# A change to a kernel

A Trainium2 kernel in raw Bass. Each change is traced through the code before it is run; then its result is given, and at the end why.

## The inputs

From the reference program:

~~~python
kernel_name = 'mk_macaron_d2_jaxref_r8_463be0'
~~~

The reference program's inputs, by name, type and shape:

~~~text
L0_attn_x: float32 [1, 1024, 512]
L0_attn_bv_q: float32 [4, 128]
L0_attn_bv_k: float32 [4, 128]
L0_attn_bv_v: float32 [4, 128]
L0_ffn_Wq: float32 [64, 512]
L0_ffn_Wr: float32 [48, 64]
L0_ffn_aux_keys: float32 [128, 64]
L0_ffn_aux_values: float32 [128, 512]
L0_ffn_Wvd: float32 [32, 512]
L0_ffn_Wvu: float32 [512, 32]
L0_ffn_Wu1: float32 [128, 512]
L0_ffn_bu1: float32 [128]
L0_ffn_Wu2: float32 [1, 128]
L0_ffn_bu2: float32 [1]
L0_ffn_gate_w1: float32 []
L0_ffn_gate_bias: float32 []
L0_ffn_log_rel: float32 [128]
L1_attn_wq: float32 [512, 512]
L1_attn_wk: float32 [512, 512]
L1_attn_wv: float32 [512, 512]
L1_attn_wo: float32 [512, 512]
L1_ffn_gate_w: float32 [8, 512]
L1_ffn_w1: float32 [8, 800, 512]
L1_ffn_w2: float32 [8, 512, 800]
L1_ffn_w3: float32 [8, 800, 512]
~~~

## The kernel

This version passes the check below. Parts that the changes do not touch are left out, as marked.

~~~python
from contextlib import ExitStack
import numpy as np
import concourse.bass as bass
from concourse import mybir
ALU = mybir.AluOpType
ACT = mybir.ActivationFunctionType
AX = mybir.AxisListType
F32 = mybir.dt.float32
BF16 = mybir.dt.bfloat16
U32 = mybir.dt.uint32
P = 128
T, D = 1024, 512
NT = T // P
C = D // P
HT_ = T // 2
BOT, RDIM, NSLOT, VB = 64, 48, 128, 32
NH0 = 4
NH1, HD1 = 32, 16
GH = 4
NG = NH1 // GH
SLOTS = 6
KS = SLOTS * HD1
VC = HD1 + 1
HP = HD1 // 2
QRING = 4
NE, FF, TOPK = 8, 800, 2
SR = 32
NSTR = P // SR
NSTEP = -(-((T * TOPK + NE * (SR - 1)) // SR) // NSTR)
NBLK = NSTEP * NSTR
FH = FF // 2
# ... lines 32 to 35 left out
HOLE = -3.0e38
PSUM_F = 512
def macaron_program(nc, A, out, stages=6):
    ctx = ExitStack()
    with ctx:
# ... lines 41 to 69 left out
        STAT = sb("STAT", [P, NT, 6])
        MV = sb("MV", [P, NT, 2])
# ... lines 72 to 81 left out
        MK = sb("MK", [BOT + 1, 2 * NSLOT])
# ... lines 83 to 86 left out
        ARENA_F = 36000
        arena = sb("arena", [P, ARENA_F])
        def carve(first=0):
            at = [first]
# ... lines 91 to 104 left out
        PS = ctx.enter_context(nc.psum_tensor("PS", [P, 8, PSUM_F], F32))
# ... lines 106 to 108 left out
        stage_end = sem("stage_end")
# ... lines 110 to 116 left out
        def S(name):
            if name not in sems:
                sems[name] = sem(name)
            return sems[name]
        counts = {"dve": 0, "act": 0, "pool": 0}
        def chain(eng, key, s):
            def link(ins):
                counts[key] += 1
                ins.then_inc(s, 1)
# ... lines 126 to 128 left out
        def end_stage(eng, k, engines=4):
            eng.drain().then_inc(stage_end, 1)
            eng.wait_ge(stage_end, engines * (k + 1))
# ... lines 132 to 152 left out
        HS = [(H1, HT1), (H1, HT1), (H2, HT2), (H2, HT2), (H1, HT1), (H1, HT1)]
# ... lines 154 to 156 left out
        MSK = take([NT, NSLOT])
        ATT = take([NT, NSLOT])
# ... lines 159 to 167 left out
        HST = take([C, T])
# ... lines 169 to 173 left out
        AC = take([FF])
        ACT_T = take([2, FC, P])
        ACT_R = take([2, SR])
# ... lines 177 to 191 left out
        at = 2 * D + 2 * C * P
        OHL = arena[:, at:at + NT * TOPK * P // 2].bitcast(BF16).rearrange("p (a b) -> p a b", b=P)
        yb = YB.rearrange("p u d -> p (u d)").bitcast(BF16)
        OHH = yb[:, 0:3 * NT * TOPK * NSTEP].rearrange("p (a n b) -> p a n b", n=3, b=NSTEP)
        RT = sb("RT", [P, 1160])
        rt = [0]
        def rtake(shape, dt=F32, parts=P):
            n = int(np.prod(shape))
            words = n if dt in (F32, U32) else (n + 1) // 2
            ap = RT[0:parts, rt[0]:rt[0] + words]
# ... lines 202 to 210 left out
        LG = rtake([NT, NE])
# ... lines 212 to 218 left out
        MM = rtake([NT + 1, NE], BF16)
        NB32 = rtake([NE, T // SR])
# ... lines 221 to 239 left out
        HD = nc.dram_tensor("h_scratch", [T, D], F32, kind="Internal").ap()
        YS = nc.dram_tensor("y_scratch", [1 + TOPK * T + NBLK * SR, D], F32, kind="Internal").ap()
        take = carve()
        CS = take([2, T])
        RO = take([2, 2, HT_])
        PARTS = take([2, 6, HT_], BF16)
        REC = take([4 * GH])
        MST = take([T], BF16)
        MP = take([2, GH, NT])
        NM = take([NT, GH])
        M3 = take([NT, GH, 3], BF16)
        WQKV = take([3, C, D])
        TR = take([2, HT_])
        QT = take([QRING, GH, T], BF16)
# ... lines 254 to 259 stand in the diff
        MASKW = U[:].bitcast(BF16)
        OTM = H1
        OTT = HT1
        CSD = nc.dram_tensor("cs_scratch", [1, 2 * T], F32, kind="Internal").ap()
        SPD = nc.dram_tensor("split_scratch", [2, 2, 6, P, T], BF16, kind="Internal").ap()
        block = ctx.enter_context(nc.Block())
        def cols(J, i):
            return max(J * HT_, i * P), (J + 1) * HT_
# ... lines 268 to 275 left out
        def sp_init(eng):
            for i in range(NT):
                eng.dma_start(X[:, i, :], A["x"][i * P:(i + 1) * P, :]).then_inc(s_xin[i], 16)
            for c in range(2):
                eng.dma_start(MK[BOT:BOT + 1, c * NSLOT:(c + 1) * NSLOT], A["ffn_lr"][0:1, :]).then_inc(S("s_lr"), 16)
            for dst, name in LATE_LOADS:
                eng.dma_start(whole(dst), A[name]).then_inc(S("s_late"), 16)
            eng.wait_ge(S("s_gate0"), 1)
            eng.dma_start(gateT[:, :, 0:NE], A["gateT"]).then_inc(S("s_gate"), 16)
# ... lines 285 to 287 left out
            eng.dma_start(CSD.rearrange("o (a t) -> (o a) t", t=P), CSR).then_inc(S("s_csd"), 16)
            eng.wait_ge(stage_end, 4 * 2)
            guess_in(eng, 0, 3)
        def act_init(eng):
            eng.dma_start(ident[:], A["ident"]).then_inc(S("s_ident"), 16)
            eng.dma_start(binds, A["binds"]).then_inc(S("s_bind"), 16)
            eng.dma_start(small[:], A["small"]).then_inc(S("s_small"), 16)
            for dst, name in PRE_LOADS:
                eng.dma_start(whole(dst), A[name]).then_inc(S("s_prein"), 16)
            eng.dma_start(wu1T[:], A["ffn_wu1T"]).then_inc(S("s_wu1"), 16)
            eng.dma_start(wqT[:], A["ffn_wqT"]).then_inc(S("s_wq"), 16)
# ... lines 299 to 301 left out
            eng.copy(a1, PS[0:VB, 5, 0:NSLOT])
            eng.copy(rk, PS[0:RDIM, 6, 0:NSLOT]).then_inc(S("s_pre1c"), 1)
# ... lines 304 to 308 left out
            eng.copy(U[:], PS[:, 7, :]).then_inc(S("s_pre2c"), 1)
            for i in range(5, NT):
                act_front(eng, 0, i)
        def dve_init(eng, link):
            eng.memset(gateT[:], 0.0).then_inc(S("s_gate0"), 1)
            eng.memset(ones[:], 1.0)
            eng.memset(meanw[:], 1.0 / T).then_inc(S("s_meanw"), 1)
# ... lines 316 to 348 left out
        def pe_init(eng):
# ... lines 350 to 353 left out
            for c in range(C):
                mm = eng.matmul(PS[0:VB, 5, 0:NSLOT], wvdT[:, c, :], valuesT[:, c, :], start=(c == 0), stop=(c == C - 1))
            mm.then_inc(S("s_pre1"), 1)
# ... lines 357 to 364 left out
        def pe_binds(eng):
# ... lines 366 to 368 left out
            for h in range(NH0):
                mm = eng.matmul(PS[:, 6, h * P:(h + 1) * P], headsel[:, h, :], b_hard[:, 2, :], start=True, stop=True)
# ... lines 371 to 373 left out
        def act_binds(eng):
# ... lines 375 to 377 left out
            eng.copy(CSR, PS[0:2 * NT, 5, P:2 * P]).then_inc(S("s_csr"), 1)
        def dve_front(eng, link, k, update):
            for n in range(NT + 5):
# ... lines 381 to 391 left out
                if 0 <= n - 2 < NT:
                    eng.wait_ge(s_stat, NT * k + n - 1)
                    ins = eng.bn_aggr(MV[:, n - 2, :], STAT[:, n - 2, :])
                    if n % 2:
                        ins.then_inc(s_moments, 1)
# ... lines 397 to 416 left out
        def pe_u(eng, k, J, pieces):
            for c in pieces:
                mm = eng.matmul(PS[:, 3 + J, :], wu1T[:, c, :], HS[k][1][:, c, J * HT_:(J + 1) * HT_],
                                start=(c == 0), stop=(c == C - 1))
            if c == C - 1:
                mm.then_inc(S("s_u"), 1)
# ... lines 423 to 425 left out
        def pe_ffn0(eng, k, f):
# ... lines 427 to 429 left out
            for c in range(C):
                for J in range(2):
                    mm = eng.matmul(PS[BOT * J:BOT * J + BOT, 2, :], wqT[:, c, :], HS[k][1][:, c, J * HT_:(J + 1) * HT_],
                                    start=(c == 0), stop=(c == C - 1), skip_group_check=True)
            mm.then_inc(S("s_q"), 1)
            pe_u(eng, k, 1, (0, 1))
            def scores(J):
                eng.wait_ge(S("s_qc"), 2 * f + J + 1)
                for i in range(4 * J, 4 * J + 4):
                    mm = eng.matmul(scores_of(i), qT[:, i * P:(i + 1) * P], MK[:], start=True, stop=True)
                mm.then_inc(S("s_sc"), 1)
# ... lines 441 to 457 left out
            for i in range(NT):
                eng.wait_ge(S("s_g"), 2 * f + i // 4 + 1)
                mm = eng.matmul(PS[:, 7, i:i + 1], gT[:, i * P:(i + 1) * P], wu2T[:], start=True, stop=True)
            mm.then_inc(S("s_lrn"), 1)
# ... lines 462 to 487 left out
        def act_gelu(eng, f, J):
            eng.wait_ge(S("s_small"), 16)
            eng.wait_ge(S("s_u"), 2 * f + J + 1)
            eng.activation(gT[:, J * HT_:(J + 1) * HT_], PS[:, 3 + J, :], ACT.Gelu_apprx_tanh, bias=bu1).then_inc(S("s_g"), 1)
        def act_ffn0(eng, link, k, f):
# ... lines 493 to 506 left out
            def turned(J):
                eng.wait_ge(S("s_ewt"), 2 * f + J + 1)
                eng.copy(EWT[:, 4 * J:4 * J + 4, :], PS[:, 3 + J, :].rearrange("p (a t) -> p a t", a=4)).then_inc(S("s_ewc"), 1)
# ... lines 510 to 520 left out
        def dve_ffn0(eng, link, k, f):
# ... lines 522 to 528 left out
            for J in range(2):
                eng.tensor_copy(qT[0:BOT, J * HT_:(J + 1) * HT_], PS[BOT * J:BOT * J + BOT, 2, :]).then_inc(S("s_qc"), 1)
# ... lines 531 to 536 left out
            def choose(J):
                eng.wait_ge(S("s_sc"), 2 * f + J + 1)
                for i in range(4 * J, 4 * J + 4):
                    ins = eng.max(M8[:, i, :], scores_of(i)[:, 0:NSLOT])
                link(ins)
                for i in range(4 * J, 4 * J + 4):
                    ins = eng.match_replace(MSK[:, i, :], M8[:, i, :], scores_of(i)[:, 0:NSLOT], HOLE)
                link(ins)
            def mask(J):
                four = slice(4 * J, 4 * J + 4)
                link(eng.tensor_scalar(MSK[:, four, :], MSK[:, four, :], HOLE / 3, NEG, ALU.is_gt, ALU.mult))
                for i in range(4 * J, 4 * J + 4):
                    ins = eng.tensor_tensor_reduce(ATT[:, i, :], scores_of(i)[:, NSLOT:2 * NSLOT], MSK[:, i, :], 1.0, HOLE,
# ... lines 550 to 579 left out
        def pe_attn0(eng, k):
            h_in, ht_in = HS[k]
            eng.wait_ge(s_ht, NT * k + NT)
            for n in range(len(STEPS0) + LAG0):
                if n < len(STEPS0):
# ... lines 585 to 590 left out
                    mm = eng.matmul(PS[:, 2 + n % 4, 0:b - a], HST[:, h, i * P:(i + 1) * P], ht_in[:, h, a:b],
                                    start=True, stop=not diag, skip_group_check=True)
                    if diag:
                        mm = eng.matmul(PS[:, 2 + n % 4, 0:P], identb[:], mask_st[:], start=False, stop=True,
                                        skip_group_check=True)
                    mm.then_inc(S("s_s0"), 1)
                m = n - LAG0
                if m >= 0:
# ... lines 599 to 604 left out
                    for j in range(a // P, b // P):
                        jj = j - 4 * J
                        mm = eng.matmul(PS[:, 6 + g % 2, jj * P:(jj + 1) * P], AT0[:, m % 4, j * P - a:(j + 1) * P - a],
                                        h_in[:, i, h * P:(h + 1) * P], start=(i == 0 and jj == 0), stop=(i == j),
                                        skip_group_check=True)
                    mm.then_inc(S("s_av0"), 1)
# ... lines 611 to 628 left out
        def dve_attn0(eng, link, k):
            h_in, ht_in = HS[k]
            h_out = HS[k + 1][0]
            for J in range(2):
                half = slice(J * HT_, (J + 1) * HT_)
# ... lines 634 to 647 left out
            def moments(J):
                eng.wait_ge(s_x, NT * (k + 1) + 4 * J + 4)
                for j in (2 * J, 2 * J + 1):
# ... lines 651 to 653 left out
                    for i in (2 * j, 2 * j + 1):
                        ins = eng.bn_aggr(MV[:, i, :], STAT[:, i, :])
                    ins.then_inc(s_moments, 1)
# ... lines 657 to 662 left out
            for h in range(NH0):
                ins = add_head(0, h)
            ins.then_inc(s_x, 4)
# ... lines 666 to 668 left out
            for h in range(1, NH0):
                ins = add_head(1, h)
            ins.then_inc(s_x, 4)
# ... lines 672 to 682 left out
        def up_in(eng, j, a, e, cond=None):
# ... lines 684 to 686 left out
        def down_in(eng, j, e, cond=None):
            at = 0
            for part in W2A[j]:
                n = part.shape[1]
                eng.dma_start(part.rearrange("p c d -> p (c d)"),
                              A["w2a"][e, :, at:at + n].rearrange("e p c d -> p (e c d)"),
                              cond=cond).then_inc(w2_in, 16)
                at += n
        def tail_in(eng, j, e, cond=None):
            eng.dma_start(W2B[SR * j:SR * j + SR], A["w2b"][e].rearrange("e p d -> p (e d)"),
                          cond=cond).then_inc(w2_in, 16)
        def guess(j):
            return slice(2 * j, 2 * j + 1)
# ... lines 700 to 703 left out
        def sp_moe(eng, k, f):
            h, last = HS[k][0], 2 if f == 0 else 3
# ... lines 706 to 708 left out
            eng.wait_ge(stage_end, 4 * k)
# ... lines 710 to 716 left out
            for p in range(NSTEP + 1):
                if p < NSTEP:
                    now = []
                    for j in range(NSTR):
                        q = j * NSTEP + p
                        x = eng.value_load(EBX[q:q + 1, 0:1], min_val=0, max_val=2 * NE - 1)
                        now.append((bass.ds(x % NE, 1), x >= NE))
                    for a in range(2):
                        if p == 0:
                            eng.wait_ge(w13_in[a], N13 * (LOADS * f + 1))
                        elif a == 0:
# ... lines 728 to 739 left out
                        tail_in(eng, j, *late[j])
                late = now
            if f == 0:
                sp_attn1_weights(eng)
            for u in range(2):
# ... lines 745 to 750 stand in the diff
            def gather(p):
                u = p % 2
                if p == 2:
                    eng.wait_ge(S("s_xturn"), f + 1)
                elif p > 2 or f == 1:
# ... lines 756 to 771 left out
        def pe_moe(eng, k, f):
            eng.wait_ge(S("s_gate"), 16)
            def logits(q):
                eng.wait_ge(s_ht, NT * k + 2 * q + 2)
                for c in range(C):
                    mm = eng.matmul(PS[SR * c:SR * c + SR, (4, 5, 0, 1)[q], 0:2 * P], gateT[:, c, :],
                                    HS[k][1][:, c, 2 * q * P:(2 * q + 2) * P], start=True, stop=True, skip_group_check=True)
                mm.then_inc(S("s_lgt"), 1)
# ... lines 780 to 795 left out
            for i in range(NT):
                mm = eng.matmul(ranks[:, i + 1:NT + 1], onesb[:], MM[:, i:i + 1, :].broadcast_to([P, NT - i, NE]),
                                start=False, stop=(i == NT - 1), skip_group_check=True)
            mm.then_inc(S("s_rank"), 1)
            eng.wait_ge(S("s_low"), f + 1)
            first, *others = [m for t in (1, 0) for m in range(t, NT * TOPK, TOPK)]
            for m in (first, *others):
                n = 3 if m % TOPK == 1 else 2
                mm = eng.matmul(PS[:, 5, 0:n * NSTEP], OHL[:, m, :], OHH[:, m, 0:n].rearrange("p n b -> p (n b)"),
                                start=(m == first), stop=(m == others[-1]), skip_group_check=True)
            mm.then_inc(S("s_inv"), 1)
# ... lines 807 to 810 left out
            def up(p):
# ... lines 812 to 818 left out
                for c in range(C):
                    if c % 2 == 0:
                        eng.wait_ge(w13_in[c // 2], N13 * (LOADS * f + p + 2))
                    for hf in range(2):
                        for m in range(2):
                            for j in range(NSTR):
                                mm = eng.matmul(PS[SR * j:SR * j + SR, 2 * hf + m, 0:FH],
# ... lines 826 to 828 left out
                        if c == C - 1:
                            mm.then_inc(S("m_h"), 1)
                    if c == 1:
                        mm.then_inc(S("m_wf"), 1)
            def down(p):
# ... lines 834 to 843 left out
                for j in range(NSTR):
                    mm = eng.matmul(PS[SR * j:SR * j + SR, 4 + u, :], ACT_R[SR * j:SR * j + SR, u, :],
                                    W2B[SR * j:SR * j + SR, :], start=False, stop=True, skip_group_check=True)
                mm.then_inc(S("m_y"), 1)
# ... lines 848 to 852 left out
            if f == 0:
                eng.drain().then_inc(stage_end, 1)
                pe_front_attn1(eng, k + 1)
                eng.wait_ge(stage_end, 4 * (k + 1))
        def act_moe(eng, link, k, f):
# ... lines 858 to 860 left out
            eng.copy(XBT[:, 0], PS[:, 6, :].rearrange("p (c t) -> p c t", c=C)).then_inc(S("m_xfirst"), 1)
            for p in range(NSTEP + 1):
# ... lines 863 to 869 left out
                if p >= 1:
                    u = (p - 1) % 2
                    eng.wait_ge(S("m_y"), G)
                    if p >= 3 or f == 1:
                        eng.wait_ge(y_out[u], 16 * (NSTEP // 2 * f + (p - 1) // 2))
                    eng.copy(YB[:, u, :], PS[:, 4 + u, :]).then_inc(S("m_yc"), 1)
            for u in range(2):
                eng.wait_ge(y_out[u], 8 * NSTEP * (f + 1))
# ... lines 878 to 885 stand in the diff
                eng.memset(MM[:, NT, :], 0.0)
                eng.memset(onesb[:], 1.0)
                eng.tensor_copy(trib[:], tri[:])
                link(eng.tensor_scalar(starts[:], by_row[:, 0:NSTR], NSTEP / SR, block_of[:, 0:1], ALU.mult, ALU.is_equal))
                link(eng.tensor_reduce(goes_on[:], starts[:], AX.X, ALU.add))
                link(eng.tensor_scalar(goes_on[:], goes_on[:], -1.0, 1.0, ALU.mult, ALU.add))
# ... lines 892 to 897 left out
            def top_two(J):
# ... lines 899 to 901 left out
                for i in range(4 * J, 4 * J + 4):
                    ins = eng.max(V8[:, i, :], LG[:, i, :])
                link(ins)
                for i in range(4 * J, 4 * J + 4):
                    ins = eng.max_index(I8[:, i, :], V8[:, i, :], LG[:, i, :])
                link(ins)
# ... lines 908 to 914 left out
            link(eng.tensor_tensor(OH, iota8.unsqueeze(1).unsqueeze(1).broadcast_to(four),
                                   I8[:, :, 0:TOPK].unsqueeze(3).broadcast_to(four), ALU.is_equal))
            eng.tensor_tensor(MM[:, 0:NT, :], OH[:, :, 0, :], OH[:, :, 1, :], ALU.add).then_inc(S("s_mm"), 1)
            eng.wait_ge(S("s_rank"), f + 1)
            many = [P, NE, T // SR]
            link(eng.tensor_tensor(NB32, PS[:, 4, NT * NE:(NT + 1) * NE].unsqueeze(2).broadcast_to(many),
                                   by_row[:].unsqueeze(1).broadcast_to(many), ALU.is_gt))
# ... lines 922 to 924 left out
            link(eng.scalar_tensor_tensor(POSE, BASE.unsqueeze(1).broadcast_to([P, NT, NE]), float(SR),
                                          PS[:, 4, 0:NT * NE].rearrange("p (a b) -> p a b", a=NT), ALU.mult, ALU.add))
            link(eng.tensor_tensor(POSK, OH, POSE.unsqueeze(2).broadcast_to(four), ALU.mult))
# ... lines 928 to 930 left out
            link(eng.tensor_tensor(CUTS, pos.unsqueeze(2).broadcast_to(shape),
                                   by_stream[:].unsqueeze(1).broadcast_to(shape), ALU.is_ge))
# ... lines 933 to 935 left out
            link(eng.tensor_tensor(GE, ROW.unsqueeze(2).broadcast_to(high),
                                   by_row[:, 0:NSTEP + 1].unsqueeze(1).broadcast_to(high), ALU.is_ge))
# ... lines 938 to 979 left out
            def product(G, hf):
                eng.wait_ge(S("m_sg"), 2 * G + hf + 1)
                half = AC[:, hf * FH:(hf + 1) * FH]
                eng.tensor_tensor(half, half, PS[:, 2 * hf + 1, 0:FH], ALU.mult).then_inc(S("m_act"), 1)
            for p in range(NSTEP):
# ... lines 985 to 992 left out
                for a in range(NSTR):
                    rows = slice(SR * a, SR * a + SR)
                    eng.transpose(ACT_R[rows, u, :], AC[rows, FC * P:FF])
                    for b in range(NSTR):
                        src = AC[rows, 0:FC * P].rearrange("p (c f) -> p c f", c=FC)
                        tr = eng.transpose(ACT_T[SR * b:SR * b + SR, u, :, rows], src[:, :, SR * b:SR * b + SR])
# ... lines 999 to 1009 left out
        QSLOT = (0, 0, 1, 1, 0, 2)
        KSLOT = (0, 1, 0, 1, 2, 0)
        SCALE1 = HD1 ** -0.5
        WORK = [("qk", 1, 0, 0), ("qk", 0, 0, 0), ("qk", 1, 0, 1), ("qk", 0, 0, 1),
                ("qk", 1, 1, 0), ("qk", 0, 1, 0), ("qk", 1, 1, 1), ("qk", 0, 1, 1),
                ("v", 0), ("v", 1), ("v", 2), ("v", 3), ("v", 4), ("v", 5), ("v", 6), ("v", 7)]
        QK_AT = [w for w, it in enumerate(WORK) if it[0] == "qk"]
        STEPS1 = [(J, i) for J in range(2) for i in range(4 * J + 4)]
        LEAD1 = 1.25
        def plan_attn1():
# ... lines 1020 to 1033 stand in the diff
                at = 0.0
                for h in range(GH):
                    for i in range(NT):
                        at += i + 2
                        maxima.append((g - LEAD1 + at / (44.0 * GH), ("max", g, h, i)))
                maxima.append((g + 1 - LEAD1, ("shift", g)))
                maxima.append((g + 1 - LEAD1 + 0.08, ("mtr", g)))
            others = []
            for g in range(NG):
                at = 0.0
                for n, (J, i) in enumerate(STEPS1):
                    lo, hi = cols(J, i)
                    for h in range(GH):
                        at += 1 + (hi - lo) / P
                        others.append((g + at / (48.0 * GH), ("exp", g, J, i, h)))
                    if n >= 1:
                        others.append((g + at / (48.0 * GH), ("av", g) + STEPS1[n - 1]))
                    if n == 4:
                        others.append((g + at / (48.0 * GH), ("oc", g, 0)))
                others.append((g + 1 + 2e-3, ("av", g, 1, 7)))
                others.append((g + 1 + 2e-3, ("oc", g, 1)))
                others.append((g + 0.5, ("turn", g, 0)))
                others.append((g + 1.06, ("turn", g, 1)))
                if g + QRING < NG:
                    others.append((g + 1 + 2e-3, ("ld", g + QRING)))
            for w in range(8, 16):
# ... lines 1060 to 1066 stand in the diff
        RING1 = [u for u in PLAN1 if u[0] in ("max", "mtr", "turn")]
        RING_AT = {u: m for m, u in enumerate(RING1)}
        RING_BANK, RING_FREE = {}, {}
        def lay_ring():
            held, at = [0] * 4, 0
            for m, u in enumerate(RING1):
                n = 1 if u[0] == "max" and u[3] < 4 else 2
                if n == 2 and at % 2:
                    at += 1
                banks = [(at + j) % 4 for j in range(n)]
# ... lines 1077 to 1079 left out
                at += n
# ... lines 1081 to 1086 left out
                yield unit, n
        def ring(u):
            return RING_BANK[u]
        def done_before(w, kind):
            return sum(it[0] == kind for it in WORK[:w])
        def qk_of(w):
            return WORK[w][1:]
        def restack(eng, x, g):
            dst, slots = ((QT, QSLOT), (KT, KSLOT))[x]
            for s in range(SLOTS):
# ... lines 1097 to 1131 stand in the diff
                elif u[0] == "mtr":
                    g = u[1]
                    eng.wait_ge(S("s_md"), RING_AT[u] + 1)
                    if g >= QRING:
                        eng.wait_ge(S("s_av"), 12 * (g - QRING + 1))
                    for h in range(GH):
                        eng.dma_start(QT[KS:KS + 3, g % QRING, h, :], MST[3 * h:3 * h + 3, :]).then_inc(S("s_mr"), 16)
            eng.wait_ge(S("s_av"), 12 * NG)
            for j in range(3):
                guess_in(eng, 1, j)
        def pool_attn1(eng, link, k):
            eng.memset(VA[:, :, 0:NH1 * VC].rearrange("p a (h c) -> p a h c", c=VC)[:, :, :, HD1:VC], 1.0)
            eng.memset(VA[:, :, NH1 * VC:VAW], 1.0).then_inc(S("s_va1"), 1)
            eng.wait_ge(S("s_va1"), 1)
            for r in range(len(QK_AT)):
# ... lines 1147 to 1150 left out
        def pe_project(eng, k, w, j):
            at = 4 + 2 * (w % 2)
            if j == 0 and w >= 2:
                eng.wait_ge(S("s_rope"), done_before(w - 1, "qk"))
                if done_before(w - 1, "v"):
                    eng.wait_ge(S("s_vc"), done_before(w - 1, "v"))
# ... lines 1157 to 1164 stand in the diff
                i = WORK[w][1]
                mm = eng.matmul(PS[:, at, :], HS[k][1][:, j, i * P:(i + 1) * P], WQKV[:, 2, j, :],
                                start=(j == 0), stop=(j == C - 1))
                last = j == C - 1
            if last:
                mm.then_inc(S("s_proj"), 1)
        EARLY1 = 2
# ... lines 1172 to 1178 stand in the diff
                for j in range(2 * C):
                    pe_project(eng, k, w, j)
                pe_front(eng, k, 4 + 2 * w)
                pe_front(eng, k, 5 + 2 * w)
        def pe_attn1(eng, k):
            eng.wait_ge(s_ht, NT * k + NT)
            for u, n in numbered():
                kind = u[0]
                if u in RING_AT and RING_FREE[u]:
                    eng.wait_ge(S("s_md"), RING_FREE[u])
                if kind == "pm":
                    if u[1] >= EARLY1:
                        pe_project(eng, k, *u[1:])
# ... lines 1192 to 1199 stand in the diff
                                        KT[0:KS, slot, h, lo:hi], start=True, stop=True)
                    mm.then_inc(S("s_mf"), 1)
                elif kind == "mtr":
                    g = u[1]
                    eng.wait_ge(S("s_m3"), g + 1)
                    for i in range(NT):
                        tr = eng.transpose(PS[0:3 * GH, ring(u), :].bitcast(BF16)[:, i * P:(i + 1) * P],
                                           M3[:, i].rearrange("p h k -> p (h k)"), identb[:])
                    tr.then_inc(S("s_mf"), 1)
                elif kind == "exp":
                    g, J, i, h = u[1:]
                    slot = g % QRING
                    lo, hi = cols(J, i)
                    if n == 0:
                        eng.wait_ge(S("s_kones"), 16)
                        eng.wait_ge(S("s_rope"), len(QK_AT))
                        eng.wait_ge(S("s_vc"), NT)
                    if J == 0 and i == 0 and h == 0:
                        eng.wait_ge(S("s_mr"), 16 * GH * (g + 1))
# ... lines 1219 to 1222 left out
                    mm = eng.matmul(bank[:, 0:hi - lo], KT[0:KS + 3, slot, h, i * P:(i + 1) * P],
                                    QT[0:KS + 3, slot, h, lo:hi], start=True, stop=not diag, skip_group_check=True)
                    if diag:
                        mm = eng.matmul(bank[:, 0:P], identb[:], mask_st[:], start=False, stop=True,
                                        skip_group_check=True)
                    mm.then_inc(S("s_st"), 1)
                elif kind == "av":
                    g, J, i = u[1:]
                    lo, hi = cols(J, i)
                    eng.wait_ge(S("s_p"), GH * (n + 1))
                    if i == 0 and 2 * g + J > 0:
                        eng.wait_ge(S("s_oc"), 2 * g + J)
                    for h in range(GH):
                        mm = eng.matmul(PS[32 * h:32 * h + 32, 7, lo - J * HT_:HT_],
                                        VA[:, i, (GH * g + h) * VC:(GH * g + h) * VC + 32],
                                        PB[:, n % 3, h, 0:hi - lo],
                                        start=(i == 0), stop=(i == 4 * J + 3), skip_group_check=True)
                    mm.then_inc(S("s_av"), 1)
                elif kind == "turn":
# ... lines 1242 to 1248 left out
            for i in range(NT + 1):
# ... lines 1250 to 1255 left out
                if i >= 1:
# ... lines 1257 to 1260 left out
                    for c in range(C):
                        mm = eng.matmul(PS[:, 4 + j % 4, :], OTT[:, c, j * P:(j + 1) * P], WO[:, c, :],
                                        start=(c == 0), stop=(c == C - 1))
                    mm.then_inc(S("s_wop"), 1)
# ... lines 1265 to 1268 left out
        def act_attn1(eng, link, k):
            for u, n in numbered():
                kind = u[0]
                if kind == "vc":
                    i = u[1]
                    w = WORK.index(("v", i))
                    if i == 0:
                        eng.wait_ge(S("s_va1"), 1)
# ... lines 1277 to 1291 stand in the diff
                    eng.wait_ge(S("s_r1"), r + 1)
                    eng.copy(PARTS[:, r % 2, 2:4, :], RO[:, r % 2]).then_inc(S("s_p2"), 1)
                elif kind == "exp":
                    g, J, i, h = u[1:]
                    lo, hi = cols(J, i)
                    if n == 0:
                        eng.wait_ge(S("s_proj"), len(WORK))
                    eng.wait_ge(S("s_st"), n + 1)
                    if n >= 3 * GH:
                        eng.wait_ge(S("s_av"), n // GH - 2)
                    eng.activation(PB[:, (n // GH) % 3, h, 0:hi - lo], PS[:, 4 + n % 3, 0:hi - lo], ACT.Exp,
                                   scale=SCALE1).then_inc(S("s_p"), 1)
                elif kind == "oc":
                    g, J = u[1:]
                    eng.wait_ge(S("s_av"), 12 * g + (4 if J == 0 else 12))
                    if g >= 1:
                        eng.wait_ge(S("s_mf"), RING_AT[("turn", g - 1, J)] + 1)
                    eng.copy(OT[:, J, :], PS[:, 7, :]).then_inc(S("s_oc"), 1)
            for i in range(NT):
                eng.wait_ge(S("s_ottr"), i + 1)
                eng.copy(OTT[:, :, i * P:(i + 1) * P],
# ... lines 1313 to 1317 left out
        def dve_attn1(eng, link, k):
            eng.memset(MASKW[:, 0:T - P], 0.0)
            link(eng.tensor_copy(MASKW[:, T - P:T], mask_ts[:]))
            eng.memset(MST[0:3], 1.0).then_inc(S("s_one3"), 1)
            eng.wait_ge(S("s_cs"), 16)
            for u, n in numbered():
                kind = u[0]
                if kind == "rope":
                    r = u[1]
                    w = QK_AT[r]
                    J = qk_of(w)[2]
                    t = slice(J * HT_, (J + 1) * HT_)
                    even, odd = PS[:, 4 + 2 * (w % 2), :], PS[:, 5 + 2 * (w % 2), :]
                    eng.wait_ge(S("s_proj"), w + 1)
                    if r >= 2:
                        eng.wait_ge(S("s_p3"), r - 1)
                    eng.tensor_tensor(RO[:, r % 2, 0, :], even, CS[:, 0, t], ALU.mult)
                    eng.tensor_tensor(RO[:, r % 2, 1, :], odd, CS[:, 0, t], ALU.mult)
                    if r >= 1:
                        eng.wait_ge(S("s_radd"), r)
                    eng.tensor_tensor(TR[:, 0, :], odd, CS[:, 1, t], ALU.mult)
                    eng.tensor_tensor(TR[:, 1, :], even, CS[:, 1, t], ALU.mult).then_inc(S("s_rope"), 1)
                elif kind == "r1":
                    r = u[1]
                    eng.wait_ge(S("s_p1"), r + 1)
                    eng.tensor_tensor(RO[:, r % 2], RO[:, r % 2], PARTS[:, r % 2, 0:2, :],
                                      ALU.subtract).then_inc(S("s_r1"), 1)
                elif kind == "p3":
                    r = u[1]
                    eng.wait_ge(S("s_p2"), r + 1)
                    eng.tensor_tensor(PARTS[:, r % 2, 4:6, :], RO[:, r % 2], PARTS[:, r % 2, 2:4, :],
                                      ALU.subtract).then_inc(S("s_p3"), 1)
# ... lines 1350 to 1356 left out
                elif kind == "shift":
                    g = u[1]
                    eng.wait_ge(S("s_md"), RING_AT[("max", g, GH - 1, NT - 1)] + 1)
# ... lines 1360 to 1364 left out
                elif kind == "mtr":
                    g = u[1]
                    eng.wait_ge(S("s_mf"), RING_AT[u] + 1)
                    if g >= 1:
                        eng.wait_ge(S("s_mr"), 16 * GH * g)
                    else:
                        eng.wait_ge(S("s_kones"), 16)
                    eng.tensor_copy(MST[0:3 * GH, :], PS[0:3 * GH, ring(u), :].bitcast(BF16)).then_inc(S("s_md"), 1)
                elif kind == "turn":
                    g, J = u[1:]
                    eng.wait_ge(S("s_mf"), RING_AT[u] + 1)
                    o = PS[:, ring(u), :].rearrange("p (a h c) -> p a h c", a=4, h=GH)
# ... lines 1377 to 1379 left out
                    link(eng.reciprocal(rec, o[:, :, :, HD1]))
                    eng.tensor_tensor(OTM[:, 4 * J:4 * J + 4, g * GH * HD1:(g + 1) * GH * HD1].rearrange(
                        "p a (h d) -> p a h d", h=GH), o[:, :, :, 0:HD1],
                        rec.unsqueeze(3).broadcast_to([P, 4, GH, HD1]), ALU.mult).then_inc(S("s_md"), 1)
# ... lines 1384 to 1387 left out
        def instance(k):
            return SL[:k].count(SL[k])
        @block.sync
        def _(sp):
            sp_init(sp)
            for k, kind in enumerate(SL):
                if kind == "moe":
                    sp_moe(sp, k, instance(k))
# ... lines 1396 to 1402 left out
        def _(pool):
            link = chain(pool, "pool", c_pool)
            pool_init(pool, link)
            for k, kind in enumerate(SL):
                if kind in ("ffn0", "attn0"):
                    pool_front(pool, link, k + 1)
                elif kind == "moe":
                    pool_moe(pool, link, k, instance(k))
                else:
                    pool_attn1(pool, link, k)
                end_stage(pool, k)
        @block.scalar
        def _(act):
            link = chain(act, "act", c_act)
            act_init(act)
            for k, kind in enumerate(SL):
                if kind == "ffn0":
                    act_ffn0(act, link, k, instance(k))
                elif kind == "attn0":
                    act_attn0(act, link, k)
                elif kind == "moe":
# ... lines 1424 to 1430 stand in the diff
            dve_init(dve, link)
            for k, kind in enumerate(SL):
                if kind == "ffn0":
                    dve_ffn0(dve, link, k, instance(k))
                elif kind == "attn0":
                    dve_attn0(dve, link, k)
                elif kind == "moe":
                    dve_moe(dve, link, k, instance(k))
                else:
                    dve_attn1(dve, link, k)
                end_stage(dve, k)
        @block.tensor
        def _(pe):
            pe_init(pe)
            for k, kind in enumerate(SL):
                if kind == "ffn0":
                    pe_ffn0(pe, k, instance(k))
                elif kind == "attn0":
                    pe_attn0(pe, k)
                elif kind == "moe":
                    pe_moe(pe, k, instance(k))
                else:
                    pe_attn1(pe, k)
                if not (kind == "moe" and instance(k) == 0):
                    end_stage(pe, k)
def laid_out(x):
# ... lines 1457 to 1459 left out
    def rows(w):
# ... lines 1461 to 1475 left out
    wqkv = np.stack([x[f"L1_attn_w{n}"].T.reshape(C, P, D) for n in "qkv"], 0)
    return {
        "x": c(x["L0_attn_x"].reshape(T, D)),
# ... lines 1479 to 1481 left out
        "blk_iota": c(np.broadcast_to(np.arange(NBLK, dtype=f32)[None, :, None], (1, NBLK, NE))),
        "headsel": c(np.broadcast_to(np.eye(NH0, dtype=f32)[:, :, None], (NH0, NH0, P))),
        "ffn_wqT": rows(x["L0_ffn_Wq"].T), "ffn_wu1T": rows(x["L0_ffn_Wu1"].T), "ffn_wu2T": c(x["L0_ffn_Wu2"].T),
        "ffn_lr": c(np.broadcast_to(x["L0_ffn_log_rel"][None, :], (P, NSLOT))),
        "gateT": rows(x["L1_ffn_gate_w"].T), "valuesT": rows(x["L0_ffn_aux_values"].T),
# ... lines 1487 to 1507 left out
~~~

## The check

Each version is built for the chip and then run in the instruction-level simulator with its race detector on. The run must end, and the outputs must be finite and agree with the reference within bounds. A version can fail by a data race, a semaphore race, a deadlock, NaN or inf, wrong values, a read of memory that it has not written, or a refusal by the build. The simulator fills memory that was never written with NaN and refuses most reads of bytes that still belong to an earlier tile. The race detector takes semaphore waits and drains, with what follows from them, as order. Queue order serves between TensorE's matmuls and transposes, except in the row-tile case below; on another engine it does not order a compute instruction's write after an earlier compute instruction's read, whatever the distance. It also counts as data races, when nothing orders them, two engines on one PSUM bank and 32-partition quadrant, reads included; two matmuls from different row tiles of one tiling mode into one bank and quadrant; and two Pool instructions in which different Q7 cores both read or both write the same 16 partitions, the cores being counted from each operand's start partition. A wait on an engine's compute instruction covers its earlier compute instructions. Most reads of SBUF or PSUM bytes last written under another tensor's name are refused, padding included.

## Change 1, to the kernel above

~~~diff
--- before.py
+++ after.py
@@ -254,6 +254,7 @@
         KT = take([QRING, GH, T], BF16)
         VAW = NH1 * VC + (32 - VC)
         VA = take([NT, VAW])
+        WRAW = arena[:, 26464:26464 + 2 * C * D].rearrange("p (n c d) -> p n c d", n=2, c=C)
         PB = WQKV.rearrange("p n c d -> p (n c d)").rearrange("p (a h t) -> p a h t", a=3, h=GH)
         WO = CS.rearrange("p n t -> p (n t)").rearrange("p (c d) -> p c d", c=C)
         OT = HT1[:, 0, :].rearrange("p (a t) -> p a t", a=2)
@@ -745,6 +746,9 @@
                 eng.wait_ge(y_out[u], 8 * NSTEP * (f + 1))
             for i in range(NT):
                 rows_back(eng, i, 0)
+            if f == 0:
+                eng.wait_ge(S("s_csd"), 16)
+                eng.dma_start(CS.rearrange("p n t -> p (n t)"), CSD.broadcast_to([P, 2 * T])).then_inc(S("s_cs"), 16)
         def rows_back(eng, i, j):
             eng.dma_start(YT[:, i, j, :], YS[1 + j * T + i * P:1 + j * T + (i + 1) * P, :]).then_inc(yl_in[i], 16)
         def pool_moe(eng, link, k, f):
@@ -878,8 +882,11 @@
             for i in range(NT):
                 rows_back(eng, i, 1)
             if f == 0:
+                act_attn1_weights(eng)
+                eng.drain().then_inc(stage_end, 1)
                 for i in range(NT):
                     act_front(eng, k + 1, i)
+                eng.wait_ge(stage_end, 4 * (k + 1))
         def dve_moe(eng, link, k, f):
             if f == 0:
                 eng.wait_ge(S("s_late"), 16 * len(LATE_LOADS))
@@ -1020,14 +1027,10 @@
             def project(w):
                 return [("pm", w, j) for j in range(8 if WORK[w][0] == "qk" else 4)]
             def split(r):
-                return [("r1", r), ("p3", r), ("sw", r)]
+                return [("r1", r), ("p3", r), ("direct" if r < 4 else "sw", r)]
             plan = []
             for w in range(8):
                 plan += project(w) + [("rope", w)] + (split(w - 1) if w >= 1 else [])
-                if w == 4:
-                    plan.append(("ld", 0))
-                if w == 6:
-                    plan.append(("ld", 1))
             plan += split(7)
             maxima = []
             for g in range(NG):
@@ -1060,7 +1063,6 @@
                 at = (w - 8) * LEAD1 / 8 - LEAD1
                 others += [(at + LEAD1 / 8 * j / 4, u) for j, u in enumerate(project(w))]
                 others.append((at + LEAD1 / 8 * 0.99, ("vc", w - 8)))
-            others += [(0.4 * LEAD1 - LEAD1, ("ld", 2)), (0.8 * LEAD1 - LEAD1, ("ld", 3))]
             both = sorted(maxima + others, key=lambda u: u[0])
             return plan + [u for _, u in both]
         PLAN1 = plan_attn1()
@@ -1097,35 +1099,51 @@
                 rows = SPD[x][g // 4].rearrange("(a r) (f h) t -> a (r f) h t", r=2, f=HP)
                 eng.dma_start(dst[s * HD1:(s + 1) * HD1, g % QRING],
                               rows[slots[s], :, (g % 4) * GH:(g % 4 + 1) * GH]).then_inc(S(f"s_ld{g % QRING}"), 16)
+        def direct(eng, r, slots):
+            x, half, J = qk_of(QK_AT[r])
+            dst, parts = ((QT, QSLOT), (KT, KSLOT))[x]
+            eng.wait_ge(S("s_p3"), r + 1)
+            for s in slots:
+                a = parts[s]
+                for b in range(2):
+                    eng.dma_start(dst[s * HD1 + b * HP:s * HD1 + (b + 1) * HP, :, :, J * HT_:(J + 1) * HT_],
+                                  PARTS[:, r % 2, 2 * a + b]).then_inc(S(f"s_dr{r % 2}"), 16)
         def sp_attn1_weights(eng):
             eng.wait_ge(S("m_y"), NSTEP)
-            for n in (1, 0, 2):
-                eng.dma_start(WQKV[:, n], A["wqkv"][:, n]).then_inc(S("s_wqkv"), 16)
+            for n in (1, 0):
+                eng.dma_start(WRAW[:, n], A["wqkv"][:, n]).then_inc(S("s_wraw"), 16)
+            eng.dma_start(WQKV[:, 2], A["wqkv"][:, 2]).then_inc(S("s_wv"), 16)
+        def act_attn1_weights(eng):
+            eng.wait_ge(S("s_wraw"), 32)
+            for n in (1, 0):
+                for c in range(C):
+                    for half in range(2):
+                        cols2 = slice(half * 256, (half + 1) * 256)
+                        ins = eng.copy(WQKV[:, n, c, cols2].rearrange("p (two f h) -> p two f h", two=2, f=HP),
+                                       WRAW[:, n, c, cols2].rearrange("p (h f two) -> p two f h", f=HP, two=2))
+            ins.then_inc(S("s_wqk"), 1)
         def sp_attn1(eng, k):
             eng.wait_ge(stage_end, 4 * k)
-            eng.wait_ge(S("s_csd"), 16)
-            eng.dma_start(CS.rearrange("p n t -> p (n t)"), CSD.broadcast_to([P, 2 * T])).then_inc(S("s_cs"), 16)
             eng.wait_ge(S("s_one3"), 1)
             eng.dma_start(KT[KS:KS + 3].rearrange("p r h t -> p (r h) t"),
                           MST[0:3].unsqueeze(1).broadcast_to([3, QRING * GH, T])).then_inc(S("s_kones"), 16)
             for u, n in numbered():
-                if u[0] == "sw":
+                if u[0] == "direct":
+                    direct(eng, u[1], (0, 1, 2))
+                elif u[0] == "sw":
                     r = u[1]
                     x, half, J = qk_of(QK_AT[r])
                     eng.wait_ge(S("s_p3"), r + 1)
                     for a in range(SLOTS):
-                        eng.dma_start(SPD[x][half, a, :, J * HT_:(J + 1) * HT_].rearrange("(f h) t -> h f t", f=HP),
-                                      PARTS[:, r % 2, a]).then_inc(S(f"s_pw{r % 2}"), 16)
+                        eng.dma_start(SPD[x][half, a, :, J * HT_:(J + 1) * HT_], PARTS[:, r % 2, a]).then_inc(S(f"s_pw{r % 2}"), 16)
                 elif u[0] == "ld":
                     g = u[1]
                     half = g // 4
                     for b in range(2):
-                        eng.wait_ge(S(f"s_pw{b}"), 32 * SLOTS * (half + 1))
-                    if g >= QRING:
-                        eng.wait_ge(S("s_av"), 12 * (g - QRING + 1))
+                        eng.wait_ge(S(f"s_pw{b}"), 32 * SLOTS)
+                    eng.wait_ge(S("s_av"), 12 * (g - QRING + 1))
                     restack(eng, 1, g)
-                    if g >= QRING:
-                        restack(eng, 0, g)
+                    restack(eng, 0, g)
                     if g == QRING:
                         eng.wait_ge(S("s_rope"), len(QK_AT))
                         eng.dma_start(WO, A["wo"]).then_inc(S("s_wo"), 16)
@@ -1157,8 +1175,8 @@
             if WORK[w][0] == "qk":
                 x, half, J = qk_of(w)
                 par, c = j // C, j % C
-                wcols = WQKV[:, x, c, half * 256:(half + 1) * 256].rearrange("p (m two) -> p two m", two=2)
-                mm = eng.matmul(PS[:, at + par, :], wcols[:, par], HS[k][1][:, c, J * HT_:(J + 1) * HT_],
+                first = half * 256 + par * P
+                mm = eng.matmul(PS[:, at + par, :], WQKV[:, x, c, first:first + P], HS[k][1][:, c, J * HT_:(J + 1) * HT_],
                                 start=(c == 0), stop=(c == C - 1))
                 last = j == 2 * C - 1
             else:
@@ -1172,7 +1190,8 @@
         def pe_front_attn1(eng, k):
             for i in range(4):
                 pe_front(eng, k, i)
-            eng.wait_ge(S("s_wqkv"), 48)
+            eng.wait_ge(S("s_wqk"), 1)
+            eng.wait_ge(S("s_wv"), 16)
             eng.wait_ge(s_ht, NT * k + 4)
             eng.wait_ge(S("m_yc"), NSTEP)
             for w in range(EARLY1):
@@ -1192,8 +1211,11 @@
                 elif kind == "max":
                     g, h, i = u[1:]
                     slot, b, wide = g % QRING, ring(u), (i + 1) * P
-                    if h == 0 and i == 0:
-                        eng.wait_ge(S(f"s_ld{slot}"), 16 * 2 * SLOTS * (g // QRING + 1))
+                    if h == 0 and i == 0 and g < QRING:
+                        for b in range(2):
+                            eng.wait_ge(S(f"s_dr{b}"), 64 * SLOTS)
+                    elif h == 0 and i == 0:
+                        eng.wait_ge(S(f"s_ld{slot}"), 16 * 2 * SLOTS * (g // QRING))
                     for lo in range(0, wide, HT_):
                         hi = min(lo + HT_, wide)
                         mm = eng.matmul(PS[:, b + lo // HT_, 0:hi - lo], QT[0:KS, slot, h, i * P:(i + 1) * P],
@@ -1277,15 +1299,15 @@
                     eng.wait_ge(S("s_proj"), w + 1)
                     eng.copy(VA[:, i, 0:NH1 * VC].rearrange("p (h c) -> p h c", c=VC)[:, :, 0:HD1],
                              PS[:, 4 + 2 * (w % 2), :].rearrange("p (h d) -> p h d", d=HD1)).then_inc(S("s_vc"), 1)
-                elif kind == "ld" and u[1] < QRING:
-                    for b in range(2):
-                        eng.wait_ge(S(f"s_pw{b}"), 32 * SLOTS)
-                    restack(eng, 0, u[1])
+                elif kind == "direct":
+                    direct(eng, u[1], (3, 4, 5))
                 elif kind == "r1":
                     r = u[1]
                     eng.wait_ge(S("s_radd"), r + 1)
-                    if r >= 2:
-                        eng.wait_ge(S(f"s_pw{r % 2}"), 16 * SLOTS * (r // 2))
+                    if 2 <= r < 6:
+                        eng.wait_ge(S(f"s_dr{r % 2}"), 32 * SLOTS * (r // 2))
+                    elif r >= 6:
+                        eng.wait_ge(S(f"s_pw{r % 2}"), 16 * SLOTS)
                     eng.copy(PARTS[:, r % 2, 0:2, :], RO[:, r % 2]).then_inc(S("s_p1"), 1)
                 elif kind == "p3":
                     r = u[1]
@@ -1424,7 +1446,8 @@
                     act_moe(act, link, k, instance(k))
                 else:
                     act_attn1(act, link, k)
-                end_stage(act, k)
+                if not (kind == "moe" and instance(k) == 0):
+                    end_stage(act, k)
         @block.vector
         def _(dve):
             link = chain(dve, "dve", c_dve)
~~~

### Trace

1. The hunks in order.
- WRAW: new view of arena words 26464 to 30560.
- sp_moe: the CS load and `s_cs` move to the end of the first MoE.
- act_moe: weight permutation, early `stage_end` increment, then fronts and wait.
- Plan: "direct" for r<4, "ld" 0..3 removed.
- `direct`: PARTS to QT/KT, on `s_dr0/1`.
- Weights: `s_wraw`, `s_wv`, `s_wqk` replace `s_wqkv`.
- sp_attn1: half 0 direct, SPD only for half 1, new counts.
- pe_project: contiguous weight columns. pe_front_attn1: new waits.
- PE "max": waits on `s_dr`, looping over a name `b`.
- ACT: direct for slots 3..5, new r1 waits. Its end_stage is skipped for the first MoE.

2. Does WRAW touch live bytes? Carving in words, assuming F32 as the default: CS 0, RO 2048, PARTS 4096, REC 7168, MST 7184, MP 7696, NM 7760, M3 7792, WQKV 7840, TR 13984, QT 15008, KT 23200, VA 31392, end 35864. WRAW lies wholly inside KT. `sp_attn1_weights` waits `m_y` >= 18, so all first-MoE matmuls and the copies feeding them are past. The MoE carving at 26464 is left out. The first KT write is the `s_kones` DMA after `stage_end`; ACT increments after a drain that follows its WRAW reads. That side closes.

3. Does the early CS load hit a live MoE tensor at 0..2048? OHL starts at 2*D+2*C*P = 2048, so smaller staging buffers sit below it. SP has waited both `y_out` at 144 (9 trips of 16), hence all `m_y` too. YT needs 8192 words and was already loaded beside WQKV at 7840..13984, so a contiguous YT in the arena cannot start below 7840. No conflict is visible. DVE reads CS after `s_cs` >= 16.

4. Deadlock around the early stage end? ACT waits `s_wraw` 32. SP issues those DMAs after `m_y`, with no dependence on ACT fronts. ACT copies, increments `s_wqk`, and drains; then it runs the fronts. PE runs fronts 0..3, then waits `s_wqk` and `s_ht`. ACT and PE increment early, Pool and DVE at their own end, total four per stage. Nobody increments again before passing 4*(k+1). No cycle.

5. With ACT fronts still running, can attn1 work collide? DVE writes MASKW (U) and MST, Pool writes VA, SP writes KT rows 96..98. PE waits `s_ht` NT*k+NT before its attn1 banks. The act_front body is left out; its visible purpose is the H/HT front, and nothing shown overlaps.

6. The permutation: WRAW column h*16+f*2+two goes to column two*128+f*16+h. PE takes `first = half*256 + par*128`, so output partition is f*16+h instead of h*8+f. CS is one row broadcast over partitions, so rope is indifferent. SPD formerly received "(f h)" through a rearrangement; now the rows already have that order. restack is unchanged and correct. The ACT copy is SBUF to SBUF, three free dims, legal.

7. `direct`: destination `[8,4,4,512]`, source `[128,512]`. Stream order of destination is f, slot, h, t; source partition f*16+4*slot+h agrees. Part 2a+b goes to partitions 16s+8b+f, as restack's (r f). Differently shaped DMA sides already appeared in the old SPD store. The Trainium skill warns of later dims that step partitions in SBUF; here dim 0 alone steps partitions in each pattern. r=0..3 are x=1,0,1,0, all half 0, J 0,0,1,1: QT and KT of slots 0..3 are filled.

8. Counts. Each r gives 6 DMAs from SP and 6 from ACT, 192 on `s_dr{r%2}`. r1 at r=2,3 waits 32*6*1 = 192; r=4,5 wait 384, the total; r=6,7 wait `s_pw` 96, from r=4,5. PE waits 64*6 = 384 on both. r=2's DMAs need p3(2), which follows ACT's wait of 192, so no mixed increments. Loads g=4..7 wait `s_pw` 192 = two rounds of 96. `s_ld` reaches 192 per slot; PE waits 16*12*1. The waits on `s_av` still guard slot reuse.

9. PE "max": `slot, b, wide = g % QRING, ring(u), ...` and then `for b in range(2)`. After that loop b is 1 for (g,0,0), g=0..3. The matmul writes `PS[:, b + lo // HT_]`, bank 1. What is ring(u)? g=0: at=0, bank 0. So scores of block 0 of head 0 go to the wrong bank.

10. Does that make a race? Position of (g,0,0): one head uses 4+8 = 12 banks, a group 48, so (1,0,0) is at 48, bank 0. Group 1 admits mtr(0) after i=3 and turn(0,0) after head 2, each two banks: 100, bank 0. Group 2 admits mtr(1), turn(0,1) between i=2 and i=3 of head 1 (with padding, 4), and turn(1,0): 156, bank 0. Each time the preceding unit holds 2,3 and the one before 0,1. The wait for bank 0's holder therefore also frees bank 1. The following (g,0,1) uses bank 1, a TensorE write in queue order. Its own count orders DVE's read. No race follows, assuming the left-out ring code waits for the last holder.

11. What does DVE read for (g,0,0)? Presumably ring(u), bank 0: at g=0 older MoE or front data, later the scores of block 6 of head 3. Those bytes are written, in the same PS tensor, and PE's earlier writes are covered by the wait on `s_mf`. The value found is only a row maximum. It feeds the M3 shift row, added to scores before `ACT.Exp` with scale 0.25, and the output is divided by column HD1's sum over the same weights. A wrong common shift cancels unless exp overflows or underflows, needing a mismatch in the hundreds. Real exp scores use banks 4..6 and are unaffected.

12. Weighing: the wrong bank is certain but its effect cancels in normalisation for ordinary score sizes. Remaining risks are the unseen carving under WRAW and large scores. The riskiest new access is ACT's WRAW read before KT is written, closed by `eng.drain().then_inc(stage_end, 1)`. The forecast is a pass, with wrong values or overflow as the main alternative.

Verdict before the run: it passes the check (chance of passing: 69 in 100).

### Result

The version produced NaN or inf.

~~~text
NonfiniteError: dt.float32@PS_set+2048:[[4096, 128], [1, 512]]_acted has 20 nonfinite elements, 0.030517578125%
~~~

## Trying a fix

Step 9's clobbered `b` is the fault. `PS_set+2048` with stride 4096 and 512 columns is bank 4, read whole by `ACT.Exp`; head 0's `("exp", g, 0, 0, 0)` has n = 48g, hence that bank. The 20 nonfinite elements fit step 11's overflow from a wrong maximum.

~~~diff
--- before.py
+++ after.py
@@ -1213,6 +1213,6 @@
                     slot, b, wide = g % QRING, ring(u), (i + 1) * P
                     if h == 0 and i == 0 and g < QRING:
-                        for b in range(2):
-                            eng.wait_ge(S(f"s_dr{b}"), 64 * SLOTS)
+                        for parity in range(2):
+                            eng.wait_ge(S(f"s_dr{parity}"), 64 * SLOTS)
                     elif h == 0 and i == 0:
                         eng.wait_ge(S(f"s_ld{slot}"), 16 * 2 * SLOTS * (g // QRING))
~~~

With the loop name changed, `b` keeps `ring(u)`, so the scores of block 0 of head 0 land in the bank reserved for that unit in groups 0 to 3. Both waits stay at 384, and no count or space changes. The other new loops over `b` do not use an outer `b` afterwards. The remaining risk is a second fault, likely in left-out lines: the carving under `WRAW` or `CS`, or fronts that run past the early `stage_end`. A pass is the likelier outcome. Chance of passing: 86 in 100.

The patched version passed the check.

The pass confirms that keeping `b` at `ring(u)` removes the nonfinite values; it names neither the group that overflowed nor the value read as its maximum, and the patched version was not run on a chip. The patch cures the fault. It adds no order and gives up no overlap or part of the change. The forecast's worry about fronts and carving was, as it said, about left-out lines. No other printed place shows the slip.

## Why change 1 failed

The deciding rule is Python scoping, and it comes from the code alone: a `for` statement binds its variable in the enclosing function, and the name keeps its last value after the loop. Before the change, the branch held one `eng.wait_ge(S(f"s_ld{slot}"), ...)` and no loop, so nothing rebound `b` between its assignment and the matmul. A chip would get the same wrong bank address and be harmed (not run).

The trace in hindsight. Step 9 found the fault exactly. Step 11 then excused it: a wrong common shift "cancels unless exp overflows or underflows, needing a mismatch in the hundreds", and step 12 took "ordinary score sizes" for granted. With scale 0.25, a score more than about 355 above its shift overflows fp32. Nothing printed bounds the scores, nor the unrelated values likely left in bank 0. The DVE lines that take the maximum are left out, so that they read the bank `ring(u)` is inferred.

The printed code pointed the other way. It computes a maximum for every query row, carries it in three bf16 parts (`M3 = take([NT, GH, 3], BF16)`) and stacks six bf16 slots per operand. None of this bounds a score, and the shift is the guard on `ACT.Exp` that the printed lines show. A certain write to the wrong bank therefore deserved to outweigh a cancellation that holds only within the exponent range.

The weight permutation, the `direct` addressing and the `s_dr`, `s_pw` and `s_ld` counts of steps 6 to 8 recount correctly, and the patched version passed with all of them in place. Step 5 is too broad where it says that PE waits for `s_ht` at NT*k+NT before its attn1 banks: `pe_front_attn1` lets the first two projections write banks 4 to 7 after `eng.wait_ge(s_ht, NT * k + 4)` and the wait on `m_yc`. That had no part in the failure.

To carry over. When an added loop sits between the assignment of a name and its use, check that its loop variable does not reuse that name. Do not excuse a wrong softmax maximum by cancellation unless the difference between the scores and the value used in its place is bounded so that exp can neither overflow nor underflow.
